# A change to a kernel

A Trainium2 kernel in Tile. Each change is traced through the code before it is run; then its result is given, and at the end why.

## The inputs

From the reference program:

~~~python
kernel_name = 'mk_seq_preln_d1_jaxref_r4_29c9e0'
_drawn_inputs = setup_inputs
def setup_inputs(seed: int=0):
    np.random.seed(seed)
    _w = jnp.asarray
    def _L0_attn_setup():
        import jax, jax.numpy as jnp
        import numpy as np
        NUM_HEADS = 16
        def _l2_normalize_complex(z):
            n = jnp.sqrt(jnp.sum(jnp.abs(z) ** 2, axis=-1, keepdims=True))
            return z / n
        key = jax.random.key(seed)
        k1, k2, k3, k4 = jax.random.split(key, 4)
        B, S, D = (4, 1024, 512)
        scale = 1.0 / np.sqrt(D)
        return {'x': jax.random.normal(k1, (B, S, D), dtype=jnp.float32), 'W_q': jax.random.normal(k2, (D, D), dtype=jnp.float32) * scale, 'W_kv': jax.random.normal(k3, (D, D), dtype=jnp.float32) * scale, 'W_o': jax.random.normal(k4, (D, D), dtype=jnp.float32) * scale}
    _L0_attn_in = _L0_attn_setup()
    def _L0_ffn_setup():
        import jax, jax.numpy as jnp
        import numpy as np
        B, S, H, I = (1, 64, 512, 1536)
        def _quantized_matmul(x, w, scale):
            wq = w.astype(jnp.float8_e4m3fn).astype(x.dtype)
            y = jnp.einsum('bsi,io->bso', x, wq)
            return y * scale
        key = jax.random.key(seed)
        ks = jax.random.split(key, 7)
        return {'x': jax.random.normal(ks[0], (B, S, H), dtype=jnp.float32), 'gate_w': jax.random.normal(ks[1], (H, I), dtype=jnp.float32) * 0.02, 'up_w': jax.random.normal(ks[2], (H, I), dtype=jnp.float32) * 0.02, 'down_w': jax.random.normal(ks[3], (I, H), dtype=jnp.float32) * 0.02, 'gate_scale': jax.random.uniform(ks[4], (I,), dtype=jnp.float32, minval=0.5, maxval=1.5), 'up_scale': jax.random.uniform(ks[5], (I,), dtype=jnp.float32, minval=0.5, maxval=1.5), 'down_scale': jax.random.uniform(ks[6], (H,), dtype=jnp.float32, minval=0.5, maxval=1.5)}
    _L0_ffn_in = _L0_ffn_setup()
    _d = {'L0_attn_x': _L0_attn_in['x'], 'L0_attn_W_q': _L0_attn_in['W_q'], 'L0_attn_W_kv': _L0_attn_in['W_kv'], 'L0_attn_W_o': _L0_attn_in['W_o'], 'L0_ffn_gate_w': _L0_ffn_in['gate_w'], 'L0_ffn_up_w': _L0_ffn_in['up_w'], 'L0_ffn_down_w': _L0_ffn_in['down_w'], 'L0_ffn_gate_scale': _L0_ffn_in['gate_scale'], 'L0_ffn_up_scale': _L0_ffn_in['up_scale'], 'L0_ffn_down_scale': _L0_ffn_in['down_scale']}
    _x0 = _d['L0_attn_x']
    _d['L0_attn_x'] = jax.random.normal(jax.random.fold_in(jax.random.key(seed), 1), (4, 512, 512), dtype=_x0.dtype)
    del _x0
    return _d
def setup_inputs(seed=0):
    import zlib
    import numpy as np
    out = dict(_drawn_inputs(seed))
    spreads = {}
    factors = {}
    for name, (base, spread) in spreads.items():
        noise = np.random.default_rng([zlib.crc32(name.encode()), seed]).standard_normal(out[name].shape)
        drawn = base * np.exp(spread * noise) if base else spread * noise
        out[name] = jnp.asarray(drawn.astype(out[name].dtype))
    for name, factor in factors.items():
        out[name] = (out[name] * factor).astype(out[name].dtype)
    return out
~~~

## The kernel

This version passes the check below.

~~~python
from contextlib import ExitStack
import concourse.bass as bass
import concourse.tile as tile
from concourse import mybir
from concourse._compat import with_exitstack
F32 = mybir.dt.float32
I32 = mybir.dt.int32
F32R = mybir.dt.float32r
AF = mybir.ActivationFunctionType
ALU = mybir.AluOpType
AX = mybir.AxisListType
PSUM = bass.MemoryType.PSUM
P = 128
HD = 32
HK = HD // 2
EPS = 1e-5
E4M3_MIN_NORMAL = 2.0**-6
E4M3_OVERFLOW = 464.0
ROUNDER = 1.5 * 2.0**20
DOWN = 2.0**-40
HUGE = 3.0e38
@with_exitstack
def tile_fft_attention_then_fp8_ffn(
    ctx: ExitStack,
    tc: tile.TileContext,
    x: bass.AP,
    w_q: bass.AP,
    w_kv: bass.AP,
    w_oT: bass.AP,
    gate_w: bass.AP,
    up_w: bass.AP,
    down_w: bass.AP,
    gate_scale: bass.AP,
    up_scale: bass.AP,
    down_scale: bass.AP,
    tables: bass.AP,
    out: bass.AP,
):
    nc = tc.nc
    B, S, D = x.shape
    FF = gate_w.shape[1]
    H = D // HD
    KC = D // P
    MC = FF // P
    TC = S // P
    NB = FF // S
    ctx.enter_context(tc.manual_schedule())
    const = ctx.enter_context(tc.tile_pool(name="const", bufs=1))
    big = ctx.enter_context(tc.tile_pool(name="big", bufs=6))
    work = ctx.enter_context(tc.tile_pool(name="work", bufs=2))
    ps = ctx.enter_context(tc.tile_pool(name="ps", bufs=2, space=PSUM))
    dram = ctx.enter_context(tc.tile_pool(name="dram", bufs=1, space=bass.MemoryType.DRAM))
    chunks = [(b, c) for b in range(B) for c in range(TC)]
    N = len(chunks)
    tab = const.tile([P, 5, P], F32, name="tab")
    nc.sync.dma_start(tab, tables)
    fwd, inv, tri, ones, ident = (tab[:, i, :] for i in range(5))
    xt = {}
    def load_x(i):
        b, c = chunks[i]
        t = work.tile([P, D], F32, tag="x", name=f"x_{b}_{c}", bufs=6)
        nc.sync.dma_start(t, x[b, c * P : (c + 1) * P, :])
        xt[i] = t
    def big_tile(name, dtype=F32):
        return big.tile([P, KC, D], dtype, tag="big", name=name)
    load_x(0)
    raw = []
    for i, w in enumerate((w_q, w_kv, w_oT)):
        t = big_tile(f"raw{i}")
        nc.sync.dma_start(t, w.rearrange("(k p) n -> p k n", p=P))
        raw.append(t)
        if i < 2:
            load_x(i + 1)
    gus = const.tile([P, 2, MC], F32, name="gus")
    dsc = const.tile([P, D], F32, name="dsc")
    nc.scalar.dma_start(gus[:, 0, :], gate_scale)
    nc.scalar.dma_start(gus[:, 1, :], up_scale)
    nc.scalar.dma_start(dsc, down_scale.partition_broadcast(P))
    nhalf = const.tile([P, 2 * H], F32, name="nhalf")
    nc.gpsimd.memset(nhalf, -0.5)
    tri_r = const.tile([P, P], F32R, name="tri_r")
    ones_r = const.tile([P, P], F32R, name="ones_r")
    nc.vector.tensor_copy(tri_r, tri)
    nc.vector.tensor_copy(ones_r, ones)
    wg = const.tile([P, KC, FF], F32R, name="wg")
    wu = const.tile([P, KC, FF], F32R, name="wu")
    wd = const.tile([P, MC, D], F32R, name="wd")
    y_all = dram.tile([B, TC, P, D], F32, name="y_all")
    wq = big_tile("wq")
    wkv = big_tile("wkv")
    wo = big_tile("wo")
    def fold_in(w, r):
        for i in range(KC):
            pw = ps.tile([P, D], F32, tag="acc", name="pw", bufs=4)
            for j in range(KC):
                nc.tensor.matmul(
                    pw[:, j * P : (j + 1) * P],
                    lhsT=r[:, j, i * P : (i + 1) * P],
                    rhs=fwd,
                    start=True,
                    stop=True,
                )
            nc.scalar.copy(w[:, i, :], pw)
    def fold_out(w, r):
        for j in range(KC):
            pw = ps.tile([P, D], F32, tag="acc", name="pw", bufs=4)
            nc.tensor.matmul(pw, lhsT=inv, rhs=r[:, j, :], start=True, stop=True)
            nc.scalar.copy(w[:, j, :], pw)
    QN = 1024
    QH = QN // D
    units = []
    for n in range(NB):
        for dst, src in ((wg, gate_w), (wu, up_w), (wd, down_w)):
            for k in range(0, KC, QH):
                if src is down_w:
                    to = dst[:, n * KC + k : n * KC + k + QH, :]
                else:
                    to = dst[:, k : k + QH, n * D : (n + 1) * D]
                units.append((to, src, n, k))
    staged = {}
    quant = {}
    def load_unit(u):
        _, src, n, k = units[u]
        if k == 0:
            t = big_tile("rawf")
            if src is down_w:
                rows = src[n * KC * P : (n + 1) * KC * P, :]
            else:
                rows = src[:, n * D : (n + 1) * D]
            nc.sync.dma_start(t, rows.rearrange("(k p) n -> p k n", p=P))
            staged[u] = staged[u + 1] = t
    def quant_abs(u):
        if u >= len(units):
            return
        k = units[u][3]
        w = staged[u][:, k : k + QH, :]
        a = work.tile([P, QH, D], F32, tag="qa", name=f"qa_{u}")
        nc.scalar.activation(a, w, AF.Abs, scale=DOWN)
        quant[u] = (w, a)
    def quant_step(u):
        if u not in quant:
            return
        w, a = quant[u]
        m = work.tile([P, QH, D], F32, tag="qm", name=f"qm_{u}", bufs=1)
        nc.vector.tensor_scalar(
            m.bitcast(I32), a.bitcast(I32), 0x7F800000, None, ALU.bitwise_and
        )
        nc.gpsimd.tensor_scalar(a, a, -E4M3_OVERFLOW * DOWN, HUGE, ALU.add, ALU.mult)
        quant[u] = (w, a, m)
    def quant_floor(u):
        if u in quant:
            _, a, m = quant[u]
            nc.vector.scalar_tensor_tensor(m, a, E4M3_MIN_NORMAL * DOWN, m, ALU.max, ALU.max)
    def quant_round(u):
        if u in quant:
            w, a, m = quant.pop(u)
            nc.vector.scalar_tensor_tensor(a, m, ROUNDER / DOWN, w, ALU.mult, ALU.add)
            nc.vector.scalar_tensor_tensor(
                units[u][0], m, -ROUNDER / DOWN, a, ALU.mult, ALU.add
            )
    def stats(src, name):
        st = work.tile([P, 6], F32, tag="st6", name=f"st_{name}")
        nc.vector.bn_stats(st, src)
        mv = work.tile([P, 2], F32, tag="mv", name=f"mv_{name}", bufs=3)
        nc.vector.bn_aggr(mv, st)
        rstd = work.tile([P, 1], F32, tag="rstd", name=f"rstd_{name}", bufs=3)
        nc.gpsimd.tensor_scalar(rstd, mv[:, 1:2], EPS, None, ALU.add)
        nc.gpsimd.tensor_tensor(rstd, rstd, nhalf[:, 0:1], ALU.pow)
        return mv, rstd
    def normed(src, mv_rstd, name):
        mv, rstd = mv_rstd
        xn = work.tile([P, D], F32, tag="xn", name=f"xn_{name}")
        nc.vector.tensor_scalar(xn, src, mv[:, 0:1], rstd, ALU.subtract, ALU.mult)
        return xn
    def transpose(src, name):
        pt = ps.tile([P, KC, P], F32, tag="tp", name=f"pt_{name}")
        for k in range(KC):
            nc.tensor.transpose(pt[:, k, :], src[:, k * P : (k + 1) * P], ident)
        return pt
    def heads(t):
        return t.rearrange("p (h f) -> p h f", f=HD)
    st_x, xns, xnTs, pqs, sss, rns, qns, kns, sums, cums, qvs, qvTs, pos = (
        {} for _ in range(13)
    )
    def nm(i):
        return "%d_%d" % chunks[i]
    def x_stats(i):
        st_x[i] = stats(xt[i], f"a{nm(i)}")
    def x_norm(i):
        xns[i] = normed(xt[i], st_x.pop(i), f"a{nm(i)}")
    def x_transpose(i):
        pt = transpose(xns.pop(i), f"a{nm(i)}")
        xnTs[i] = work.tile([P, KC, P], F32, tag="T", name=f"xnT_{nm(i)}", bufs=3)
        nc.scalar.copy(xnTs[i], pt)
    def spectrum(i, j):
        if j == 0:
            pqs[i] = []
            sss[i] = work.tile([P, 2, H], F32, tag="ss", name=f"ss_{nm(i)}")
        pq = ps.tile([P, D], F32, tag="acc", name=f"pq{j}_{nm(i)}", bufs=4)
        w = (wq, wkv)[j]
        for k in range(KC):
            nc.tensor.matmul(
                pq, lhsT=xnTs[i][:, k, :], rhs=w[:, k, :], start=k == 0, stop=k == KC - 1
            )
        pqs[i].append(pq)
    def squares(i, j):
        sq = work.tile([P, D], F32, tag="tmp", name=f"sq{j}_{nm(i)}", bufs=3)
        nc.scalar.activation(sq, pqs[i][j], AF.Square)
        nc.vector.tensor_reduce(sss[i][:, j, :], heads(sq), AX.X, ALU.add)
    def norms(i):
        rns[i] = work.tile([P, 2, H], F32, tag="rn", name=f"rn_{nm(i)}")
        nc.gpsimd.tensor_tensor(
            rns[i].rearrange("p a h -> p (a h)"),
            sss.pop(i).rearrange("p a h -> p (a h)"),
            nhalf,
            ALU.pow,
        )
    def scaled(i, j, t):
        nc.vector.tensor_tensor(
            heads(t),
            heads(pqs[i][j]),
            rns[i][:, j, :].unsqueeze(2).to_broadcast([P, H, HD]),
            ALU.mult,
        )
    def k_scaled(i):
        kn = work.tile([P, D], F32, tag="kn", name=f"kn_{nm(i)}", bufs=3)
        scaled(i, 1, kn)
        kh = work.tile([P, D], F32R, tag="kh", name=f"kh_{nm(i)}", bufs=3)
        kl = work.tile([P, D], F32R, tag="kl", name=f"kl_{nm(i)}", bufs=3)
        nc.scalar.copy(kh, kn)
        kns[i] = (kn, kh, kl)
    def k_low(i):
        kn, kh, kl = kns[i]
        nc.vector.tensor_tensor(kl, kn, kh.bitcast(F32), ALU.subtract)
    def q_scaled(i):
        qns[i] = work.tile([P, D], F32, tag="qn", name=f"qn_{nm(i)}")
        scaled(i, 0, qns[i])
    def k_sum(i):
        c = chunks[i][1]
        if c == 0:
            sums[i + 1] = kns[i]
        elif c + 1 < TC:
            s = work.tile([P, D], F32, tag="ksum", name=f"ksum_{nm(i)}")
            nc.gpsimd.tensor_tensor(s, sums[i][0], kns[i][0], ALU.add)
            sh = work.tile([P, D], F32R, tag="sh", name=f"sh_{nm(i)}")
            sl = work.tile([P, D], F32R, tag="sl", name=f"sl_{nm(i)}")
            nc.scalar.copy(sh, s)
            sums[i + 1] = (s, sh, sl)
    def k_sum_low(i):
        if 0 < chunks[i][1] < TC - 1:
            s, sh, sl = sums[i + 1]
            nc.vector.tensor_tensor(sl, s, sh.bitcast(F32), ALU.subtract)
    def running(i):
        cum = ps.tile([P, D], F32, tag="b", name=f"cum_{nm(i)}")
        parts = [(tri_r, v) for v in kns[i][1:]]
        if chunks[i][1] > 0:
            parts = [(ones_r, v) for v in sums[i][1:]] + parts
        for n, (w, v) in enumerate(parts):
            nc.tensor.matmul(cum, lhsT=w, rhs=v, start=n == 0, stop=n == len(parts) - 1)
        cums[i] = cum
    def products(i):
        qn, cum = qns.pop(i), cums.pop(i)
        qv = work.tile([P, D], F32, tag="qv", name=f"qv_{nm(i)}")
        cross = work.tile([P, D], F32, tag="tmp", name=f"cross_{nm(i)}", bufs=3)
        qh, ch, vh, xh = heads(qn), heads(cum), heads(qv), heads(cross)
        nc.vector.tensor_tensor(qv, qn, cum, ALU.mult)
        nc.vector.tensor_tensor(xh[:, :, :HK], qh[:, :, :HK], ch[:, :, HK:], ALU.mult)
        nc.vector.tensor_tensor(xh[:, :, HK:], qh[:, :, HK:], ch[:, :, :HK], ALU.mult)
        nc.gpsimd.tensor_tensor(
            vh[:, :, 1:HK], vh[:, :, 1:HK], vh[:, :, HK + 1 :], ALU.subtract
        )
        nc.gpsimd.tensor_tensor(
            vh[:, :, HK + 1 :], xh[:, :, 1:HK], xh[:, :, HK + 1 :], ALU.add
        )
        qvs[i] = qv
    def v_transpose(i):
        pt = transpose(qvs.pop(i), f"v{nm(i)}")
        qvTs[i] = work.tile([P, KC, P], F32, tag="T", name=f"qvT_{nm(i)}", bufs=3)
        nc.scalar.copy(qvTs[i], pt)
    def project(i):
        po = ps.tile([P, D], F32, tag="b", name=f"po_{nm(i)}")
        qvT = qvTs.pop(i)
        for k in range(KC):
            nc.tensor.matmul(
                po, lhsT=qvT[:, k, :], rhs=wo[:, k, :], start=k == 0, stop=k == KC - 1
            )
        pos[i] = po
    def finish(i):
        b, c = chunks[i]
        y = xt.pop(i)
        nc.vector.tensor_tensor(y, pos.pop(i), y, ALU.add)
        nc.sync.dma_start(y_all[b, c], y)
    ys, yhs, yls, st_y = {}, {}, {}, {}
    def load_y(b):
        ys[b] = big_tile(f"ys_{b}")
        nc.sync.dma_start(ys[b], y_all[b].rearrange("c p d -> p c d"))
    def y_stats(b, c):
        st_y[b, c] = stats(ys[b][:, c, :], f"f{b}_{c}")
    def y_norm(b, c):
        if c == 0:
            yhs[b] = big_tile(f"yh_{b}", F32R)
            yls[b] = big_tile(f"yl_{b}", F32R)
        xns["y", b, c] = normed(ys[b][:, c, :], st_y.pop((b, c)), f"f{b}_{c}")
    def y_transpose(b, c):
        pt = transpose(xns.pop(("y", b, c)), f"f{b}_{c}")
        s = slice(c * P, (c + 1) * P)
        hi, lo = yhs[b][:, :, s], yls[b][:, :, s]
        nc.scalar.copy(hi, pt)
        nc.vector.tensor_tensor(lo, pt, hi.bitcast(F32), ALU.subtract)
    def ffn(b, between):
        yh, yl = yhs.pop(b), yls.pop(b)
        y = ys.pop(b)
        fused = {}
        pd = []
        for m in range(MC + 1):
            if m < MC:
                pgu = []
                for j, w in enumerate((wg, wu)):
                    p = ps.tile([P, S], F32, tag="b", name=f"gu{j}_{b}_{m}")
                    for k in range(KC):
                        for v in (yh, yl):
                            nc.tensor.matmul(
                                p,
                                lhsT=w[:, k, m * P : (m + 1) * P],
                                rhs=v[:, k, :],
                                start=k == 0 and v is yh,
                                stop=k == KC - 1 and v is yl,
                            )
                    pgu.append(p)
                g = work.tile([P, S], F32, tag="tmp", name=f"g_{b}_{m}", bufs=3)
                nc.scalar.activation(g, pgu[0], AF.Silu, scale=gus[:, 0, m : m + 1])
                f = work.tile([P, S], F32, tag="qn", name=f"f_{b}_{m}")
                nc.vector.scalar_tensor_tensor(
                    f, pgu[1], gus[:, 1, m : m + 1], g, ALU.mult, ALU.mult
                )
                fh = work.tile([P, S], F32R, tag="kh", name=f"fh_{b}_{m}", bufs=3)
                fl = work.tile([P, S], F32R, tag="kl", name=f"fl_{b}_{m}", bufs=3)
                nc.scalar.copy(fh, f)
                between(m, 0)
                nc.vector.tensor_tensor(fl, f, fh.bitcast(F32), ALU.subtract)
                fused[m] = (fh, fl)
            if m > 0:
                for c in range(TC):
                    if m == 1:
                        pd.append(ps.tile([P, D], F32, tag="acc", name=f"pd_{b}_{c}", bufs=4))
                    for v in fused[m - 1]:
                        nc.tensor.matmul(
                            pd[c],
                            lhsT=v[:, c * P : (c + 1) * P],
                            rhs=wd[:, m - 1, :],
                            start=m == 1 and v is fused[m - 1][0],
                            stop=m == MC and v is fused[m - 1][1],
                        )
            between(m, 1)
        for c in range(TC):
            o = work.tile([P, D], F32, tag="qv", name=f"o_{b}_{c}")
            nc.vector.tensor_tensor(o, pd[c], dsc, ALU.mult)
            nc.gpsimd.tensor_tensor(o, o, y[:, c, :], ALU.add)
            nc.sync.dma_start(out[b, c * P : (c + 1) * P, :], o)
    U1 = 12
    def at(f, i, *more):
        if 0 <= i < N:
            f(i, *more)
    for i in range(2):
        x_stats(i)
        x_norm(i)
    x_transpose(0)
    fold_in(wq, raw[0])
    fold_in(wkv, raw[1])
    for i in range(N + 3):
        u = i - 1
        at(spectrum, i, 0)
        if i == 0:
            fold_out(wo, raw[2])
        if i < U1:
            load_unit(i)
        at(x_stats, i + 2)
        if i == N - 3:
            load_y(0)
        yc = i - (N - 2)
        if 0 <= yc < TC:
            y_stats(0, yc)
        at(finish, i - 3)
        at(load_x, i + 3)
        at(k_scaled, i - 1)
        at(k_sum, i - 1)
        at(q_scaled, i - 1)
        at(k_low, i - 1)
        if u < U1:
            quant_step(u)
        at(squares, i, 0)
        at(spectrum, i, 1)
        at(k_sum_low, i - 1)
        if u < U1:
            quant_floor(u)
        at(squares, i, 1)
        at(norms, i)
        at(v_transpose, i - 2)
        at(x_norm, i + 2)
        if 0 <= yc < TC:
            y_norm(0, yc)
        at(running, i - 1)
        at(products, i - 1)
        at(project, i - 2)
        at(x_transpose, i + 1)
        if 0 <= yc < TC:
            y_transpose(0, yc)
        if u < U1:
            quant_round(u)
        if u + 1 < U1:
            quant_abs(u + 1)
    for b in range(B):
        def between(m, part, b=b):
            if b == 0:
                u = U1 + m
                if part == 0 and u < len(units):
                    if m == 0:
                        load_unit(u)
                        quant_abs(u)
                    quant_step(u)
                    quant_floor(u)
                elif part == 1 and u < len(units):
                    if u + 1 < len(units):
                        load_unit(u + 1)
                        quant_abs(u + 1)
                    quant_round(u)
            if b + 1 < B:
                c = m - (MC - TC)
                if m == MC - TC - 2 and part == 0:
                    load_y(b + 1)
                if 0 <= c < TC:
                    if part == 0:
                        y_stats(b + 1, c)
                    else:
                        y_norm(b + 1, c)
                        y_transpose(b + 1, c)
        ffn(b, between)
def _tables():
    import numpy as np
    n = np.arange(HD)[:, None]
    k = np.arange(1, HK)[None, :]
    a = 2.0 * np.pi * ((n * k) % HD) / HD
    one, alt = np.ones((HD, 1)), 1.0 - 2.0 * (n % 2)
    rt = 1.0 / np.sqrt(HD)
    fwd = np.concatenate([one * rt, np.cos(a) / 4, alt * rt, np.sin(a) / 4], axis=1)
    inv = np.concatenate([one, np.cos(a), alt, np.sin(a)], axis=1) / HD
    t = np.zeros((P, 5, P), np.float32)
    t[:, 0] = np.kron(np.eye(P // HD), fwd)
    t[:, 1] = np.kron(np.eye(P // HD), inv)
    t[:, 2] = np.triu(np.ones((P, P)))
    t[:, 3] = 1.0
    t[:, 4] = np.eye(P)
    return t
def kernel(**inputs):
    import numpy as np
    import concourse.bacc as bacc
    from concourse.bass_utils import run_bass_kernel_spmd
    def chunked(v):
        return np.ascontiguousarray(np.asarray(v).reshape(-1, P).T)
    given = {k: np.asarray(v) for k, v in inputs.items()}
    sent = {
        "x": given["L0_attn_x"],
        "w_q": given["L0_attn_W_q"],
        "w_kv": given["L0_attn_W_kv"],
        "w_oT": given["L0_attn_W_o"].T,
        "gate_w": given["L0_ffn_gate_w"],
        "up_w": given["L0_ffn_up_w"],
        "down_w": given["L0_ffn_down_w"],
        "gate_scale": chunked(given["L0_ffn_gate_scale"]),
        "up_scale": chunked(given["L0_ffn_up_scale"]),
        "down_scale": given["L0_ffn_down_scale"],
        "tables": _tables(),
    }
    nc = bacc.Bacc("TRN2", target_bir_lowering=False, num_devices=1)
    arrays, args = {}, []
    for name, a in sent.items():
        a = np.ascontiguousarray(a)
        arrays[f"in_{name}"] = a
        args.append(
            nc.dram_tensor(f"in_{name}", a.shape, mybir.dt.from_np(a.dtype), kind="ExternalInput").ap()
        )
    args.append(nc.dram_tensor("out_0", given["L0_attn_x"].shape, F32, kind="ExternalOutput").ap())
    with tile.TileContext(nc) as tc:
        tile_fft_attention_then_fp8_ffn(tc, *args)
    r = run_bass_kernel_spmd(nc, [arrays], core_ids=[0])
    return r.results[0]["out_0"]
~~~

## The check

Each version is built for the chip and then run in the instruction-level simulator with its race detector on. The run must end, and the outputs must be finite and agree with the reference within bounds. A version can fail by a data race, a semaphore race, a deadlock, NaN or inf, wrong values, a read of memory that it has not written, or a refusal by the build. The simulator fills memory that was never written with NaN and refuses most reads of bytes that still belong to an earlier tile. Tile gives a tile its slot at its first write; tiles of one tag take their slots in the order in which the code first writes them, while other ready work may be reordered; a deadlock over slots is found when the kernel is built.

## Change 1, to the kernel above

~~~diff
--- before.py
+++ after.py
@@ -307,7 +307,7 @@
         hi, lo = yhs[b][:, :, s], yls[b][:, :, s]
         nc.scalar.copy(hi, pt)
         nc.vector.tensor_tensor(lo, pt, hi.bitcast(F32), ALU.subtract)
-    def ffn(b, between):
+    def ffn(b, on_pe, behind):
         yh, yl = yhs.pop(b), yls.pop(b)
         y = ys.pop(b)
         fused = {}
@@ -336,9 +336,9 @@
                 fh = work.tile([P, S], F32R, tag="kh", name=f"fh_{b}_{m}", bufs=3)
                 fl = work.tile([P, S], F32R, tag="kl", name=f"fl_{b}_{m}", bufs=3)
                 nc.scalar.copy(fh, f)
-                between(m, 0)
                 nc.vector.tensor_tensor(fl, f, fh.bitcast(F32), ALU.subtract)
                 fused[m] = (fh, fl)
+                on_pe(m)
             if m > 0:
                 for c in range(TC):
                     if m == 1:
@@ -351,9 +351,10 @@
                             start=m == 1 and v is fused[m - 1][0],
                             stop=m == MC and v is fused[m - 1][1],
                         )
-            between(m, 1)
+            if m < MC:
+                behind(m)
         for c in range(TC):
-            o = work.tile([P, D], F32, tag="qv", name=f"o_{b}_{c}")
+            o = work.tile([P, D], F32, tag="x", name=f"o_{b}_{c}", bufs=6)
             nc.vector.tensor_tensor(o, pd[c], dsc, ALU.mult)
             nc.gpsimd.tensor_tensor(o, o, y[:, c, :], ALU.add)
             nc.sync.dma_start(out[b, c * P : (c + 1) * P, :], o)
@@ -367,19 +368,18 @@
     x_transpose(0)
     fold_in(wq, raw[0])
     fold_in(wkv, raw[1])
-    for i in range(N + 3):
+    Y0 = N - TC
+    for i in range(N):
         u = i - 1
+        yc = 2 * (i - Y0)
         at(spectrum, i, 0)
         if i == 0:
             fold_out(wo, raw[2])
         if i < U1:
             load_unit(i)
         at(x_stats, i + 2)
-        if i == N - 3:
+        if i == Y0 - 2:
             load_y(0)
-        yc = i - (N - 2)
-        if 0 <= yc < TC:
-            y_stats(0, yc)
         at(finish, i - 3)
         at(load_x, i + 3)
         at(k_scaled, i - 1)
@@ -394,47 +394,62 @@
         if u < U1:
             quant_floor(u)
         at(squares, i, 1)
+        for c in range(max(yc, 0), min(yc + 2, TC)):
+            y_stats(0, c)
         at(norms, i)
         at(v_transpose, i - 2)
         at(x_norm, i + 2)
-        if 0 <= yc < TC:
-            y_norm(0, yc)
         at(running, i - 1)
         at(products, i - 1)
         at(project, i - 2)
         at(x_transpose, i + 1)
-        if 0 <= yc < TC:
-            y_transpose(0, yc)
+        for c in range(max(yc - 2, 0), min(yc, TC)):
+            y_norm(0, c)
         if u < U1:
             quant_round(u)
         if u + 1 < U1:
             quant_abs(u + 1)
+        for c in range(max(yc - 4, 0), min(yc - 2, TC)):
+            y_transpose(0, c)
+    for u in range(U1, len(units)):
+        load_unit(u)
+    at(finish, N - 3)
+    k_scaled(N - 1)
+    q_scaled(N - 1)
+    k_low(N - 1)
     for b in range(B):
-        def between(m, part, b=b):
+        def on_pe(m, b=b):
+            if b == 0 and m == 0:
+                v_transpose(N - 2)
+                running(N - 1)
+                products(N - 1)
+                project(N - 2)
+            if b == 0 and m == 1:
+                finish(N - 2)
+                v_transpose(N - 1)
+            c = m - 8
+            if b + 1 < B and 0 <= c < TC:
+                y_transpose(b + 1, c)
+        def behind(m, b=b):
             if b == 0:
-                u = U1 + m
-                if part == 0 and u < len(units):
-                    if m == 0:
-                        load_unit(u)
-                        quant_abs(u)
+                if m == 1:
+                    project(N - 1)
+                    finish(N - 1)
+                u = U1 + m - 1
+                if u - 1 >= U1:
+                    quant_floor(u - 1)
+                    quant_round(u - 1)
+                if U1 <= u < len(units):
+                    quant_abs(u)
                     quant_step(u)
-                    quant_floor(u)
-                elif part == 1 and u < len(units):
-                    if u + 1 < len(units):
-                        load_unit(u + 1)
-                        quant_abs(u + 1)
-                    quant_round(u)
             if b + 1 < B:
-                c = m - (MC - TC)
-                if m == MC - TC - 2 and part == 0:
+                if m == 4:
                     load_y(b + 1)
-                if 0 <= c < TC:
-                    if part == 0:
-                        y_stats(b + 1, c)
-                    else:
-                        y_norm(b + 1, c)
-                        y_transpose(b + 1, c)
-        ffn(b, between)
+                if 0 <= m - 7 < TC:
+                    y_norm(b + 1, m - 7)
+                if 0 <= m - 6 < TC:
+                    y_stats(b + 1, m - 6)
+        ffn(b, on_pe, behind)
 def _tables():
     import numpy as np
     n = np.arange(HD)[:, None]
~~~

### Trace

1. The diff, hunk by hunk.
 - `ffn` takes `on_pe, behind`. `on_pe(m)` follows `fl`, and `behind(m)` runs for m < 12.
 - `o` moves from tag "qv" to tag "x" (6 slots, same [128, 512] F32 shape).
 - The main loop shrinks from N+3 = 19 to N = 16 trips. `Y0` = 12 and `yc = 2 * (i - Y0)`. `load_y(0)` moves to i = 10.
 - `y_stats` handles two chunks a trip, `y_norm` two a trip later, and `y_transpose` two a trip after that. Tags are st6 (2), mv (3), rstd (3), xn (2) and tp (2).
 - After the loop: `load_unit` for 12..17 (tag "big", 6), `finish(13)`, and chunk 15's k and q scaling.
 - The attention tail moves into `on_pe` and `behind` of batch 0 (PSUM tag "b", 2 slots). Quantising of units 12..17 is shifted by one m. Next-batch y work moves to m = 4..11.

2. Constants: B = 4, TC = 4, N = 16, KC = 4, MC = 12, and 18 units. PSUM tags are acc 4, b 2 and tp 2, so 8 banks, unchanged.

3. Is any attention step lost? Trip i = 15 does `finish(12)`, `v_transpose(13)`, `running(14)`, `products(14)` and `project(13)`. What remains is `finish(13)` and chunk 15's scaling (after the loop), then `v_transpose(14)`, `running(15)`, `products(15)`, `project(14)` (m = 0), then `finish(14)`, `v_transpose(15)`, `project(15)`, `finish(15)` (m = 1). `k_sum(15)` does nothing, because c + 1 = 4 is not below TC. The list is complete.

4. Are quantised weights ready? Units 12..15 fill wg and wu columns 1024..1535, which m = 8 reads first. `quant_round(u - 1)` at `u = U1 + m - 1` rounds them at m = 2..5. Units 16 and 17 (wd rows 8..11) are rounded at m = 6 and 7 and read from m = 9 on. At m = 8 `quant_floor(18)` falls through on `if u in quant`. Odd units load nothing since k = 2. Values hold.

5. Is y_all written before it is read? `load_y(0)` at i = 10 follows `finish(3)` at i = 6. `load_y(1)` at m = 4 needs chunks 4..7, the last finished at i = 10. `load_y(3)` sits in batch 2, well after `finish(15)`. Chunks for batch 0: stats 0,1 at i = 12 and 2,3 at i = 13; norms 0,1 at 13 and 2,3 at 14; transposes 0,1 at 14 and 2,3 at 15. Each pop follows its store.

6. Tag "big" at the end of the loop: wq, wkv, wo, ys_0, yh_0, yl_0 make six, and rawf of unit 10 is done at i = 12. Units 12 and 14 take the slots of wq and wkv. Unit 16's load waits for wo, released by `project(15)` in `behind(1)`, or for the tile of unit 12. Behind it on the sync queue stand only stores of finished chunks and later loads, and `project(15)` needs none of them. This wait crosses engines without a circle.

7. Tag "mv", `bufs=3`, by hand. At i = 12: `x_stats(14)` writes mv_a14, then `y_stats(0, 0)` and `y_stats(0, 1)` write mv_f0 and mv_f1. All three slots are full. `x_norm(14)` then reads mv_a14 and frees one. At i = 13: `x_stats(15)` takes that slot, so f0, f1 and a15 are live. Next in the code, before `x_norm(15)`, comes `y_stats(0, 2)`, whose `nc.vector.bn_aggr(mv, st)` is the first write of a fourth live tile.

8. Who could release a slot for it? mv_a15 is released by `x_norm(15)`, a `nc.vector.tensor_scalar` later in the same trip. mv_f0 and mv_f1 are released by `y_norm(0, 0)` and `y_norm(0, 1)`, also VectorE and later still. Every release stands behind the waiting instruction on its own engine. VectorE's queue is strict FIFO by the Trainium skill's PSUM page, so the engine cannot step past it. Only a builder that moves `x_norm(15)` ahead of the `bn_aggr` would escape.

9. Does the code leave that freedom? The kernel enters `tc.manual_schedule()`; its body is not printed. If code order per engine stands, the circle is complete. If ready work may be moved, `x_norm(15)` is ready and breaks it: xn_13 is already transposed, so an xn slot is free. The old order never needed this, with one y chunk per trip and at most one mv tile live.

10. Tag "xn", `bufs=2`: at i = 13 `x_norm(15)` holds one slot until `x_transpose(15)` at i = 14. `y_norm(0, 0)` takes the other, and `y_norm(0, 1)` needs a third. `x_transpose(15)` stands on TensorE behind `running(13)`, which needs kh_13 from `k_scaled(13)`, on VectorE behind `y_norm(0, 1)`. A second circle under code order.

11. PSUM tag "b": at m = 1 po_14 and gu0_1 fill both slots when gu1_1 comes. `finish(14)` stands after `f` on VectorE, and `f` reads gu1_1. However, the Silu on ScalarE reads only gu0_1 and can release that slot first, so this one can progress if the slot is chosen on release.

12. Other tags. kh and kl: chunk 15 plus fh_0 and fh_1 fit three. qn: f_0 takes the slot of qn_14. qm (1 slot): round(u-1) precedes step(u). Later batches: y_norm c at `behind(7 + c)`, transpose at `on_pe(8 + c)`, stats one ahead, within mv 3 and xn 2. In batch 0, yh_1 and yl_1 are first written at m = 8, after unit 17 is rounded at m = 7. `o` in tag "x" finds slots freed by the stores. No operand changes engine or memory.

13. Weighing: arithmetic, coverage and data order hold. Slot lifetimes do not hold in code order. The first fault met is mv at i = 13, then xn in the same trip. With manual scheduling the build is expected to find the slot circle. The remaining doubt is whether ready VectorE work may still be moved across the waiting write, in which case every circle opens and the version would pass. The forecast is a deadlock.

Verdict before the run: it deadlocks (chance of passing: 40 in 100).

### Result

The version deadlocked.

~~~text
DeadlockException: Deadlock detected!
Tile mv_f0_2_1251 (needed by I-1252, InstBNStatsAggregate from kernel.py::165) is waiting for a slot of tag 'mv' of pool 'work' (bufs=3); all of that tag's slots are held by mv_a3_3_1223, mv_f0_0_1166, mv_f0_1_1173.
If the tiles on a line above must be live at the same time, raise bufs= for their tag or give some of them another tag.
  line 498, in kernel: with tile.TileContext(nc) as tc:
~~~

## Trying a fix

Steps 7 and 8 found it: `mv_f0_2_1251` waits while `mv_a3_3_1223`, `mv_f0_0_1166` and `mv_f0_1_1173` fill `bufs=3`. Five `mv` and `rstd` slots hold that trip's overlap. Step 10's `xn` circle needs a third slot; raising counts keeps the change's order.

~~~diff
--- before.py
+++ after.py
@@ -162,7 +162,7 @@
         st = work.tile([P, 6], F32, tag="st6", name=f"st_{name}")
         nc.vector.bn_stats(st, src)
-        mv = work.tile([P, 2], F32, tag="mv", name=f"mv_{name}", bufs=3)
+        mv = work.tile([P, 2], F32, tag="mv", name=f"mv_{name}", bufs=5)
         nc.vector.bn_aggr(mv, st)
-        rstd = work.tile([P, 1], F32, tag="rstd", name=f"rstd_{name}", bufs=3)
+        rstd = work.tile([P, 1], F32, tag="rstd", name=f"rstd_{name}", bufs=5)
         nc.gpsimd.tensor_scalar(rstd, mv[:, 1:2], EPS, None, ALU.add)
         nc.gpsimd.tensor_tensor(rstd, rstd, nhalf[:, 0:1], ALU.pow)
@@ -170,5 +170,5 @@
     def normed(src, mv_rstd, name):
         mv, rstd = mv_rstd
-        xn = work.tile([P, D], F32, tag="xn", name=f"xn_{name}")
+        xn = work.tile([P, D], F32, tag="xn", name=f"xn_{name}", bufs=3)
         nc.vector.tensor_scalar(xn, src, mv[:, 0:1], rstd, ALU.subtract, ALU.mult)
         return xn
~~~

Five statistics slots cover chunk 15 and four y chunks. Three `xn` slots cover trip 13; in trip 14 TensorE frees the rest without waiting for the blocked norm. The pools grow from about 209,400 to 211,600 bytes per partition, close to the usable limit of about 212,800. Step 11's wait on tag "b" and unit 16's load still depend on releases written later on other engines, the main remaining doubt. Chance of passing: 79 in 100.

The patched version passed the check.

The pass confirms that the three raised counts together clear the build and keep values right in the simulator; the patched version was not run on a chip. The patch cures the fault by giving each `mv` tile live in trip 13 a slot of its own, and keeps the change's order. It gives up 2,176 bytes per partition. The `rstd` and `xn` counts were not tested alone. The forecast's doubts about tag "b" and unit 16's load did not come true.

## Why change 1 failed

The deciding rule has two parts. The check's text says that a tile takes its slot at its first write. Once the written order is kept on VectorE, whose queue is in order, it follows that this write cannot wait for readers placed behind it on that engine.

`stats` itself is unchanged. Before the change, one y chunk was normalised in the same trip as its stats, and no `x_stats` ran from i = 14 on, so one mv tile was live.

On a chip. The build stops while the instructions are being ordered, so no program exists and nothing reaches a chip.

The trace in hindsight. Steps 7 and 8 decided it. Step 1's remark that the quantising of units 12..17 is shifted by one m is loose: it holds for `quant_step`, but `quant_floor` and `quant_round` move by two (unit 12 from m = 0 to m = 2, as step 4 counts), which does not touch the deadlock.

The result settles step 9's doubt: `x_norm(15)` was not moved ahead, a guess the printed lines could not close. Step 10's xn circle was never reached, so no run showed it. It recounts correctly at three tiles for two slots, and the patched version removes it with `bufs=3`.

To carry over. When a software pipeline under manual scheduling is changed so that more items are started before earlier ones are consumed, count per tag the tiles live at each first write, including those of another stream sharing the tag. Where they outnumber the slots, check that some holder's release stands neither behind that write on the same engine nor behind other work that waits for it.
